# A change to a kernel

A Trainium2 kernel in raw Bass. Each change is traced through the code before it is run; then its result is given, and at the end why.

## The reference

~~~python
import numpy as np
import jax
import jax.numpy as jnp
def _softmax(x, axis=-1):
    return jax.nn.softmax(x, axis=axis)
def _gelu(x):
    return jax.nn.gelu(x, approximate=True)
def _silu(x):
    return jax.nn.silu(x)
def _sigmoid(x):
    return jax.nn.sigmoid(x)
def _layernorm(x, axis=-1, eps=1e-05):
    m = jnp.mean(x, axis=axis, keepdims=True)
    v = jnp.var(x, axis=axis, keepdims=True)
    return (x - m) / jnp.sqrt(v + eps)
def _scatter_add(tgt, idx, src, axis=0):
    return tgt.at[idx].add(src)
def _segment_sum(src, seg, n):
    return jax.ops.segment_sum(src, seg, n)
kernel_name = 'mk_rec_standalone_d1_rec_r8_3430cf'
def setup_inputs(seed: int=0):
    np.random.seed(seed)
    _w = jnp.asarray
    def _rec_inputs():
        import jax
        import jax.numpy as jnp
        _rk = jax.random.key(seed)
        r_state = -0.000928989 + 1.00043 * jax.random.normal(jax.random.fold_in(_rk, 1), (1024, 256), jnp.float32)
        r_token = jax.random.randint(jax.random.fold_in(_rk, 2), (1024,), 49, 31986, jnp.int32)
        return (r_state, r_token)
    r_state, r_token = _rec_inputs()
    def _L0_rec_setup():
        import jax, jax.numpy as jnp
        import numpy as np
        VOCAB = 4000
        HIDDEN = 256
        NLAYERS = 6
        BATCH = 512
        key = jax.random.key(seed)
        k1, k2, k3, k4 = jax.random.split(key, 4)
        state = jax.random.normal(k1, (BATCH, HIDDEN), dtype=jnp.float32)
        token = jax.random.randint(k2, (BATCH,), 0, VOCAB, dtype=jnp.int32)
        ih = jax.random.normal(k3, (NLAYERS, VOCAB, HIDDEN), dtype=jnp.float32) * 0.02
        hh = jax.random.normal(k4, (NLAYERS, HIDDEN, HIDDEN), dtype=jnp.float32) * 0.02
        return {'state': state, 'token': token, 'ih': ih, 'hh': hh}
    _L0_rec_all = _L0_rec_setup()
    _L0_rec_in = {k: v for k, v in _L0_rec_all.items() if k in ('ih', 'hh')}
    del _L0_rec_all
    return {'r_state': r_state, 'r_token': r_token, 'L0_rec_ih': _L0_rec_in['ih'], 'L0_rec_hh': _L0_rec_in['hh']}
def reference(r_state, r_token, L0_rec_ih, L0_rec_hh):
    import jax
    import jax.numpy as jnp
    def _L0_rec_ref(state, token, ih, hh):
        import jax, jax.numpy as jnp
        import numpy as np
        VOCAB = 4000
        HIDDEN = 256
        NLAYERS = 6
        BATCH = 512
        n_layers = ih.shape[0]
        for i in range(n_layers):
            gate = ih[i][token]
            state = jnp.tanh(state + jnp.matmul(state, hh[i]) * gate)
        return state
    y = _L0_rec_ref(r_state, r_token, L0_rec_ih, L0_rec_hh)
    return y
_drawn_inputs = setup_inputs
def setup_inputs(seed=0):
    import zlib
    import numpy as np
    out = dict(_drawn_inputs(seed))
    spreads = {}
    factors = {'L0_rec_ih': 3.854, 'L0_rec_hh': 3.835}
    for name, (base, spread) in spreads.items():
        noise = np.random.default_rng([zlib.crc32(name.encode()), seed]).standard_normal(out[name].shape)
        drawn = base * np.exp(spread * noise) if base else spread * noise
        out[name] = jnp.asarray(drawn.astype(out[name].dtype))
    for name, factor in factors.items():
        out[name] = (out[name] * factor).astype(out[name].dtype)
    return out
~~~

## The kernel

This version passes the check below.

~~~python
import concourse.bass as bass
from concourse import mybir
from contextlib import ExitStack
P = 128
BATCH = 1024
HIDDEN = 256
LAYERS = 6
VOCAB = 4000
KC = HIDDEN // P
QUARTERS = 4
LAST_QUARTER = QUARTERS - 1
QB = BATCH // QUARTERS
TILES = BATCH // P
TPQ = TILES // QUARTERS
PART_LAYERS = [4, 2]
PARTS = len(PART_LAYERS)
FIRST_LAYER = [sum(PART_LAYERS[:h]) for h in range(PARTS)]
STEPS = LAYERS * QUARTERS
LAST_LAYER = STEPS - QUARTERS
WARM_UP = 18
FIRST_SPLIT = QUARTERS
WEIGHTS_AFTER = {2: (0, 2), 3: (0, 6), 4: (1, 0), 5: (1, 2)}
DVE_LOW_STATE = [0, 1, 2, 3]
POOL_LOW_STATE = list(range(4, LAST_LAYER))
ORDER = [0, 1, 2, 4, 3] + list(range(5, STEPS))
AT = {n: k for k, n in enumerate(ORDER)}
GATHER_BEHIND = [5, 7, 9, 11, 13]
def recurrent_cells(nc, state_t, token, gate_rows, hh, out_t):
    f32, f32r = mybir.dt.float32, mybir.dt.float32r
    i32, u32 = mybir.dt.int32, mybir.dt.uint32
    ALU, ACT = mybir.AluOpType, mybir.ActivationFunctionType
    state_v = state_t.rearrange("(c p) (q b) -> q p c b", p=P, q=QUARTERS)
    out_v = out_t.rearrange("(c p) (q b) -> q p c b", p=P, q=QUARTERS)
    out_tile = out_t.rearrange("(c p) (t b) -> t p c b", p=P, t=TILES)
    w_v = hh.rearrange("l (c p) n -> l p c n", p=P)
    with ExitStack() as ctx:
        def sb(name, shape, dt):
            return ctx.enter_context(nc.sbuf_tensor(name, shape, dt))
        def sem(name):
            return ctx.enter_context(nc.semaphore(name))
        tok = sb("tok", [P, TILES], i32)
        tok_held = sb("tok_held", [P, TILES], f32)
        wrap = sb("wrap", [P, TILES], f32)
        row_of = sb("row_of", [P, TILES], i32)
        gate = [sb(f"gate{h}", [P, TILES, PART_LAYERS[h] * HIDDEN], f32) for h in range(PARTS)]
        w = sb("w", [P, LAYERS, KC, HIDDEN], f32)
        wr = sb("wr", [P, LAYERS, KC, 2, HIDDEN], f32r)
        s = sb("s", [P, QUARTERS, KC, QB], f32)
        sh = sb("sh", [P, QUARTERS, KC, QB], f32r)
        sl = sb("sl", [P, QUARTERS, KC, QB], f32r)
        pre = sb("pre", [P, QUARTERS, KC, QB], f32)
        gp = sb("gp", [P, QUARTERS, TPQ, HIDDEN], f32)
        ident = sb("ident", [P, P], f32)
        prod = [ctx.enter_context(nc.psum_tensor(f"prod{q}", [P, TPQ, HIDDEN], f32)) for q in range(QUARTERS)]
        turned = [ctx.enter_context(nc.psum_tensor(f"turned{q}", [P, KC, QB], f32)) for q in range(QUARTERS)]
        last_prod = [prod[LAST_QUARTER], prod[0]]
        last_turned = [turned[LAST_QUARTER], turned[0]]
        tok_in = sem("tok_in")
        state_in = [sem(f"state_in{q}") for q in range(QUARTERS)]
        w_in = [sem(f"w_in{l}") for l in range(LAYERS)]
        gate_in = [[sem(f"gate_in{h}_{t}") for t in range(TILES)] for h in range(PARTS)]
        ident_zero = sem("ident_zero")
        ident_ready = sem("ident_ready")
        index_step = sem("index_step")
        rows_ready = sem("rows_ready")
        wh_ready = sem("wh_ready")
        wl_ready = sem("wl_ready")
        sh_ready = sem("sh_ready")
        sl_dve = sem("sl_dve")
        sl_pool = sem("sl_pool")
        prod_ready = sem("prod_ready")
        gated = sem("gated")
        turn_ready = sem("turn_ready")
        pre_ready = sem("pre_ready")
        s_ready = sem("s_ready")
        out_done = sem("out_done")
        def wait_sh(eng, n):
            eng.wait_ge(sh_ready, AT[n - QUARTERS] + 1)
        def wait_sl(eng, n):
            made = n - QUARTERS
            if made in DVE_LOW_STATE:
                eng.wait_ge(sl_dve, DVE_LOW_STATE.index(made) + 1)
            else:
                eng.wait_ge(sl_pool, POOL_LOW_STATE.index(made) + 1)
        with nc.Block() as block:
            @block.sync
            def _(sp):
                def load_state(q):
                    sp.dma_start(s[:, q], state_v[q]).then_inc(state_in[q], 16)
                def load_weights(l):
                    sp.dma_start(w[:, l], w_v[l]).then_inc(w_in[l], 16)
                sp.dma_start(tok[:, :], token).then_inc(tok_in, 16)
                load_state(0)
                load_weights(0)
                load_state(1)
                sp.wait_ge(rows_ready, 1)
                load_state(2)
                load_weights(1)
                load_state(3)
                for l, (h, t) in WEIGHTS_AFTER.items():
                    sp.wait_ge(gate_in[h][t], 16)
                    load_weights(l)
                for q in range(QUARTERS - 1):
                    sp.wait_ge(s_ready, AT[LAST_LAYER + q] + 1)
                    sp.dma_start(out_v[q], s[:, q]).then_inc(out_done, 16)
                for t in range(TPQ):
                    sp.wait_ge(s_ready, STEPS + t)
                    sp.dma_start(out_tile[LAST_QUARTER * TPQ + t],
                                 s[:, LAST_QUARTER, :, t * P:(t + 1) * P]).then_inc(out_done, 16)
                sp.wait_ge(out_done, 16 * (QUARTERS - 1 + TPQ))
            @block.gpsimd
            def _(pool):
                nc.gpsimd.memset(ident[:, :], 0.0).then_inc(ident_zero, 1)
                pool.wait_ge(ident_zero, 1)
                nc.gpsimd.affine_select(out=ident[:, :], in_=ident[:, :], compare_op=ALU.not_equal, fill=1.0,
                                        base=0, pattern=[[-1, P]], channel_multiplier=1).then_inc(ident_ready, 1)
                def gather(h, t):
                    nc.gpsimd.indirect_dma_start(
                        gate[h][:, t], None, gate_rows[h],
                        bass.IndirectOffsetOnAxis(row_of[:, t:t + 1].bitcast(u32), 0),
                    ).then_inc(gate_in[h][t], 16)
                def low_state(n):
                    q = n % QUARTERS
                    pool.wait_ge(s_ready, AT[n] + 1)
                    nc.gpsimd.tensor_tensor(sl[:, q], s[:, q], sh[:, q].bitcast(f32), ALU.subtract).then_inc(sl_pool, 1)
                pool.wait_ge(rows_ready, 1)
                for t in range(TILES):
                    gather(0, t)
                for t in range(3):
                    gather(1, t)
                for n in POOL_LOW_STATE:
                    low_state(n)
                    if n in GATHER_BEHIND:
                        gather(1, 3 + GATHER_BEHIND.index(n))
            @block.scalar
            def _(act):
                def round_weights(l):
                    act.wait_ge(w_in[l], 16)
                    nc.scalar.copy(wr[:, l, :, 0], w[:, l]).then_inc(wh_ready, 1)
                def tanh(n):
                    q = n % QUARTERS
                    act.wait_ge(pre_ready, AT[n] + 1)
                    if n < LAST_LAYER:
                        nc.scalar.activation(sh[:, q], pre[:, q], ACT.Tanh).then_inc(sh_ready, 1)
                    nc.scalar.activation(s[:, q], pre[:, q], ACT.Tanh).then_inc(s_ready, 1)
                round_weights(1)
                for n in ORDER[:-1]:
                    tanh(n)
                    if n in (1, 5, 9, 13):
                        round_weights((n + 7) // QUARTERS)
                q = LAST_QUARTER
                for t in range(TPQ):
                    act.wait_ge(pre_ready, STEPS + t)
                    at = slice(t * P, (t + 1) * P)
                    nc.scalar.activation(s[:, q, :, at], pre[:, q, :, at], ACT.Tanh).then_inc(s_ready, 1)
            @block.vector
            def _(dve):
                dve.wait_ge(tok_in, 16)
                nc.vector.tensor_scalar(tok_held[:, :], tok[:, :], -float(VOCAB), float(VOCAB - 1), ALU.max, ALU.min).then_inc(index_step, 1)
                dve.wait_ge(index_step, 1)
                nc.vector.tensor_scalar(wrap[:, :], tok_held[:, :], 0.0, float(VOCAB), ALU.is_lt, ALU.mult).then_inc(index_step, 1)
                dve.wait_ge(index_step, 2)
                nc.vector.tensor_tensor(row_of[:, :], tok_held[:, :], wrap[:, :], ALU.add).then_inc(rows_ready, 1)
                def low_weights(l):
                    dve.wait_ge(wh_ready, l)
                    nc.vector.tensor_tensor(wr[:, l, :, 1], w[:, l], wr[:, l, :, 0].bitcast(f32), ALU.subtract).then_inc(wl_ready, 1)
                def low_state(n):
                    q = n % QUARTERS
                    dve.wait_ge(s_ready, AT[n] + 1)
                    nc.vector.tensor_tensor(sl[:, q], s[:, q], sh[:, q].bitcast(f32), ALU.subtract).then_inc(sl_dve, 1)
                def gates_of(n, t):
                    l, q = divmod(n, QUARTERS)
                    h = max(h for h in range(PARTS) if FIRST_LAYER[h] <= l)
                    at = (l - FIRST_LAYER[h]) * HIDDEN
                    return h, gate[h][:, q * TPQ + t[0]:q * TPQ + t[-1] + 1, at:at + HIDDEN]
                def gating(n):
                    q = n % QUARTERS
                    h, gates = gates_of(n, range(TPQ))
                    dve.wait_ge(prod_ready, AT[n] + 1)
                    for t in range(TPQ):
                        dve.wait_ge(gate_in[h][q * TPQ + t], 16)
                    nc.vector.tensor_tensor(gp[:, q], prod[q][:, :, :], gates, ALU.mult).then_inc(gated, 1)
                def sum_up(n):
                    q = n % QUARTERS
                    dve.wait_ge(turn_ready, AT[n] + 1)
                    nc.vector.tensor_tensor(pre[:, q], turned[q][:, :, :], s[:, q], ALU.add).then_inc(pre_ready, 1)
                gating(0)
                low_weights(1)
                sum_up(0)
                gating(1)
                low_state(0)
                sum_up(1)
                gating(2)
                gating(4)
                sum_up(2)
                low_state(1)
                low_weights(2)
                gating(3)
                sum_up(4)
                low_state(2)
                gating(5)
                sum_up(3)
                sum_up(5)
                low_state(3)
                gating(6)
                for n in range(7, STEPS - 1):
                    gating(n)
                    if n in (9, 13, 17):
                        low_weights((n + 3) // QUARTERS)
                    sum_up(n - 1)
                q, n = LAST_QUARTER, STEPS - 1
                for t in range(TPQ):
                    h, gates = gates_of(n, [t])
                    dve.wait_ge(prod_ready, STEPS + t)
                    nc.vector.tensor_tensor(gp[:, q, t:t + 1], last_prod[t][:, t:t + 1, :], gates, ALU.mult).then_inc(gated, 1)
                    if t == 0:
                        sum_up(n - 1)
                for t in range(TPQ):
                    at = slice(t * P, (t + 1) * P)
                    dve.wait_ge(turn_ready, STEPS + t)
                    nc.vector.tensor_tensor(pre[:, q, :, at], last_turned[t][:, :, at], s[:, q, :, at], ALU.add).then_inc(pre_ready, 1)
            @block.tensor
            def _(pe):
                def plain(n):
                    l, q = divmod(n, QUARTERS)
                    pe.wait_ge(w_in[l], 16)
                    pe.wait_ge(state_in[q], 16)
                    for t in range(TPQ):
                        for c in range(KC):
                            last = nc.tensor.matmul(prod[q][:, t, :], s[:, q, c, t * P:(t + 1) * P], w[:, l, c, :],
                                                    start=c == 0, stop=c == KC - 1)
                    last.then_inc(prod_ready, 1)
                def high(n, tiles, banks):
                    l, q = divmod(n, QUARTERS)
                    pe.wait_ge(wl_ready, l)
                    wait_sh(pe, n)
                    for half in range(2):
                        for t in tiles:
                            for c in range(KC):
                                nc.tensor.matmul(banks[t][:, t, :], sh[:, q, c, t * P:(t + 1) * P], wr[:, l, c, half],
                                                 start=half == 0 and c == 0 and t == tiles[0], stop=False,
                                                 skip_group_check=True)
                def low(n, tiles, banks):
                    l, q = divmod(n, QUARTERS)
                    wait_sl(pe, n)
                    for t in tiles:
                        for c in range(KC):
                            last = nc.tensor.matmul(banks[t][:, t, :], sl[:, q, c, t * P:(t + 1) * P], wr[:, l, c, 0],
                                                    start=False, stop=c == KC - 1, skip_group_check=True)
                    last.then_inc(prod_ready, 1)
                def turns(n, tiles, banks):
                    q = n % QUARTERS
                    for t in tiles:
                        for c in range(KC):
                            last = nc.tensor.transpose(banks[t][:, c, t * P:(t + 1) * P],
                                                       gp[:, q, t, c * P:(c + 1) * P], ident[:, :])
                    last.then_inc(turn_ready, 1)
                def turn(n):
                    pe.wait_ge(gated, AT[n] + 1)
                    turns(n, range(TPQ), [turned[n % QUARTERS]] * TPQ)
                def product(n):
                    high(n, range(TPQ), [prod[n % QUARTERS]] * TPQ)
                    low(n, range(TPQ), [prod[n % QUARTERS]] * TPQ)
                pe.wait_ge(ident_ready, 1)
                for _ in range(WARM_UP):
                    nc.tensor.transpose(turned[0][:, 0, 0:P], ident[:, :], ident[:, :])
                plain(0)
                plain(1)
                turn(0)
                plain(2)
                high(4, range(TPQ), [prod[0]] * TPQ)
                turn(1)
                low(4, range(TPQ), [prod[0]] * TPQ)
                plain(3)
                turn(2)
                turn(4)
                product(5)
                turn(3)
                high(6, range(TPQ), [prod[2]] * TPQ)
                turn(5)
                low(6, range(TPQ), [prod[2]] * TPQ)
                for n in range(7, STEPS - 1):
                    product(n)
                    turn(n - 1)
                n, q = STEPS - 1, LAST_QUARTER
                for t in range(TPQ):
                    if t == 1:
                        pe.wait_ge(gated, AT[LAST_LAYER] + 1)
                    high(n, [t], last_prod)
                    low(n, [t], last_prod)
                    if t == 0:
                        turn(n - 1)
                for t in range(TPQ):
                    pe.wait_ge(gated, STEPS + t)
                    if t == 1:
                        pe.wait_ge(pre_ready, AT[LAST_LAYER] + 1)
                    turns(n, [t], last_turned)
def kernel(r_state, r_token, L0_rec_ih, L0_rec_hh):
    import numpy as _np
    import concourse.bacc as _bacc
    from concourse import mybir as _mybir
    from concourse.bass_utils import run_bass_kernel_spmd as _run
    ih = _np.asarray(L0_rec_ih).transpose(1, 0, 2)
    arrays = {
        "state_t": _np.ascontiguousarray(_np.asarray(r_state).T),
        "token": _np.ascontiguousarray(_np.asarray(r_token).reshape(TILES, P).T),
        "hh": _np.ascontiguousarray(_np.asarray(L0_rec_hh)),
    }
    for h, l in enumerate(FIRST_LAYER):
        arrays[f"gates{h}"] = _np.ascontiguousarray(ih[:, l:l + PART_LAYERS[h]]).reshape(VOCAB, -1)
    nc = _bacc.Bacc("TRN2", target_bir_lowering=False, num_devices=1)
    dram = {n: nc.dram_tensor(f"{n}_dram", a.shape, _mybir.dt.from_np(a.dtype), kind="ExternalInput").ap() for n, a in arrays.items()}
    out_t = nc.dram_tensor("out_t_dram", (HIDDEN, BATCH), _mybir.dt.float32, kind="ExternalOutput").ap()
    recurrent_cells(nc, dram["state_t"], dram["token"], [dram[f"gates{h}"] for h in range(PARTS)], dram["hh"], out_t)
    r = _run(nc, [{f"{n}_dram": a for n, a in arrays.items()}], core_ids=[0])
    return _np.ascontiguousarray(r.results[0]["out_t_dram"].T)
~~~

## The check

Each version is built for the chip and then run in the instruction-level simulator with its race detector on. The run must end, and the outputs must be finite and agree with the reference within bounds. A version can fail by a data race, a semaphore race, a deadlock, NaN or inf, wrong values, a read of memory that it has not written, or a refusal by the build. The simulator fills memory that was never written with NaN and refuses most reads of bytes that still belong to an earlier tile.

## Change 1, to the kernel above

~~~diff
--- before.py
+++ after.py
@@ -12,23 +12,27 @@
 QB = BATCH // QUARTERS
 TILES = BATCH // P
 TPQ = TILES // QUARTERS
-PART_LAYERS = [4, 2]
+PART_LAYERS = [6]
 PARTS = len(PART_LAYERS)
 FIRST_LAYER = [sum(PART_LAYERS[:h]) for h in range(PARTS)]
 STEPS = LAYERS * QUARTERS
 LAST_LAYER = STEPS - QUARTERS
-WARM_UP = 18
-FIRST_SPLIT = QUARTERS
-WEIGHTS_AFTER = {2: (0, 2), 3: (0, 6), 4: (1, 0), 5: (1, 2)}
+WARM_UP = 8
+THIRDS = 3
+THIRD = LAYERS * HIDDEN // THIRDS
+DVE_FILLS = [(0, 0, 1), (0, 1, 1), (2, 0, 1), (0, 2, 2), (2, 2, 2), (0, 4, 2)]
+ACT_FILLS = [(1, 0, 1), (1, 1, 1), (2, 1, 1), (1, 2, 2), (1, 4, 2), (2, 4, 2)]
+DMA_FILLS = [6, 7]
 DVE_LOW_STATE = [0, 1, 2, 3]
-POOL_LOW_STATE = list(range(4, LAST_LAYER))
-ORDER = [0, 1, 2, 4, 3] + list(range(5, STEPS))
-AT = {n: k for k, n in enumerate(ORDER)}
-GATHER_BEHIND = [5, 7, 9, 11, 13]
+POOL_LOW_STATE = [4, 5, 6, 8, 7] + list(range(9, LAST_LAYER))
+DVE_LOW_WEIGHTS = [1, 2]
+POOL_LOW_WEIGHTS = {5: 3, 9: 4, 13: 5}
+ROUND_BEHIND = {0: 2, 4: 3, 8: 4, 12: 5}
 def recurrent_cells(nc, state_t, token, gate_rows, hh, out_t):
     f32, f32r = mybir.dt.float32, mybir.dt.float32r
     i32, u32 = mybir.dt.int32, mybir.dt.uint32
     ALU, ACT = mybir.AluOpType, mybir.ActivationFunctionType
+    table = gate_rows[0]
     state_v = state_t.rearrange("(c p) (q b) -> q p c b", p=P, q=QUARTERS)
     out_v = out_t.rearrange("(c p) (q b) -> q p c b", p=P, q=QUARTERS)
     out_tile = out_t.rearrange("(c p) (t b) -> t p c b", p=P, t=TILES)
@@ -38,11 +42,15 @@
             return ctx.enter_context(nc.sbuf_tensor(name, shape, dt))
         def sem(name):
             return ctx.enter_context(nc.semaphore(name))
+        def quarter_sems(name):
+            return [sem(f"{name}{q}") for q in range(QUARTERS)]
         tok = sb("tok", [P, TILES], i32)
         tok_held = sb("tok_held", [P, TILES], f32)
         wrap = sb("wrap", [P, TILES], f32)
         row_of = sb("row_of", [P, TILES], i32)
-        gate = [sb(f"gate{h}", [P, TILES, PART_LAYERS[h] * HIDDEN], f32) for h in range(PARTS)]
+        last_row = sb("last_row", [1, LAYERS * HIDDEN], f32)
+        ones = sb("ones", [1, P], f32)
+        gate = sb("gate", [P, TILES, LAYERS * HIDDEN], f32)
         w = sb("w", [P, LAYERS, KC, HIDDEN], f32)
         wr = sb("wr", [P, LAYERS, KC, 2, HIDDEN], f32r)
         s = sb("s", [P, QUARTERS, KC, QB], f32)
@@ -53,35 +61,44 @@
         ident = sb("ident", [P, P], f32)
         prod = [ctx.enter_context(nc.psum_tensor(f"prod{q}", [P, TPQ, HIDDEN], f32)) for q in range(QUARTERS)]
         turned = [ctx.enter_context(nc.psum_tensor(f"turned{q}", [P, KC, QB], f32)) for q in range(QUARTERS)]
+        spread = [turned[1 + i].rearrange("p c b -> p (c b)") for i in range(THIRDS)]
         last_prod = [prod[LAST_QUARTER], prod[0]]
         last_turned = [turned[LAST_QUARTER], turned[0]]
         tok_in = sem("tok_in")
-        state_in = [sem(f"state_in{q}") for q in range(QUARTERS)]
+        row_in = sem("row_in")
+        state_in = quarter_sems("state_in")
         w_in = [sem(f"w_in{l}") for l in range(LAYERS)]
-        gate_in = [[sem(f"gate_in{h}_{t}") for t in range(TILES)] for h in range(PARTS)]
+        gate_in = [sem(f"gate_in{t}") for t in range(TILES)]
+        fill_in = {t: sem(f"fill_in{t}") for t in DMA_FILLS}
         ident_zero = sem("ident_zero")
         ident_ready = sem("ident_ready")
+        ones_ready = sem("ones_ready")
         index_step = sem("index_step")
         rows_ready = sem("rows_ready")
+        spread_ready = sem("spread_ready")
+        filled_dve = sem("filled_dve")
+        filled_act = sem("filled_act")
         wh_ready = sem("wh_ready")
-        wl_ready = sem("wl_ready")
-        sh_ready = sem("sh_ready")
-        sl_dve = sem("sl_dve")
-        sl_pool = sem("sl_pool")
-        prod_ready = sem("prod_ready")
-        gated = sem("gated")
-        turn_ready = sem("turn_ready")
-        pre_ready = sem("pre_ready")
-        s_ready = sem("s_ready")
+        wl_dve = sem("wl_dve")
+        wl_pool = sem("wl_pool")
+        prod_ready = quarter_sems("prod_ready")
+        gated = quarter_sems("gated")
+        turn_ready = quarter_sems("turn_ready")
+        pre_ready = quarter_sems("pre_ready")
+        sh_ready = quarter_sems("sh_ready")
+        s_ready = quarter_sems("s_ready")
+        sl_dve = quarter_sems("sl_dve")
+        sl_pool = quarter_sems("sl_pool")
+        end_prod = sem("end_prod")
+        end_gated = sem("end_gated")
+        end_turn = sem("end_turn")
+        end_pre = sem("end_pre")
+        end_s = sem("end_s")
         out_done = sem("out_done")
-        def wait_sh(eng, n):
-            eng.wait_ge(sh_ready, AT[n - QUARTERS] + 1)
-        def wait_sl(eng, n):
-            made = n - QUARTERS
-            if made in DVE_LOW_STATE:
-                eng.wait_ge(sl_dve, DVE_LOW_STATE.index(made) + 1)
-            else:
-                eng.wait_ge(sl_pool, POOL_LOW_STATE.index(made) + 1)
+        def done(n):
+            return n // QUARTERS + 1
+        def fills_of(t, fills):
+            return max(i + 1 for i, (_, first, count) in enumerate(fills) if first <= t < first + count)
         with nc.Block() as block:
             @block.sync
             def _(sp):
@@ -90,21 +107,21 @@
                 def load_weights(l):
                     sp.dma_start(w[:, l], w_v[l]).then_inc(w_in[l], 16)
                 sp.dma_start(tok[:, :], token).then_inc(tok_in, 16)
-                load_state(0)
-                load_weights(0)
-                load_state(1)
-                sp.wait_ge(rows_ready, 1)
-                load_state(2)
+                for q in range(QUARTERS):
+                    load_state(q)
                 load_weights(1)
-                load_state(3)
-                for l, (h, t) in WEIGHTS_AFTER.items():
-                    sp.wait_ge(gate_in[h][t], 16)
+                for t in DMA_FILLS:
+                    sp.dma_start(gate[:, t], table[VOCAB - 1:VOCAB, :].to_broadcast([P, LAYERS * HIDDEN])).then_inc(fill_in[t], 16)
+                for l in range(2, LAYERS):
                     load_weights(l)
                 for q in range(QUARTERS - 1):
-                    sp.wait_ge(s_ready, AT[LAST_LAYER + q] + 1)
+                    sp.wait_ge(s_ready[q], LAYERS)
                     sp.dma_start(out_v[q], s[:, q]).then_inc(out_done, 16)
                 for t in range(TPQ):
-                    sp.wait_ge(s_ready, STEPS + t)
+                    if t == 0:
+                        sp.wait_ge(s_ready[LAST_QUARTER], LAYERS)
+                    else:
+                        sp.wait_ge(end_s, t)
                     sp.dma_start(out_tile[LAST_QUARTER * TPQ + t],
                                  s[:, LAST_QUARTER, :, t * P:(t + 1) * P]).then_inc(out_done, 16)
                 sp.wait_ge(out_done, 16 * (QUARTERS - 1 + TPQ))
@@ -114,76 +131,95 @@
                 pool.wait_ge(ident_zero, 1)
                 nc.gpsimd.affine_select(out=ident[:, :], in_=ident[:, :], compare_op=ALU.not_equal, fill=1.0,
                                         base=0, pattern=[[-1, P]], channel_multiplier=1).then_inc(ident_ready, 1)
-                def gather(h, t):
+                def gather(t):
+                    if t in DMA_FILLS:
+                        pool.wait_ge(fill_in[t], 16)
+                    else:
+                        pool.wait_ge(filled_dve, fills_of(t, DVE_FILLS))
+                        pool.wait_ge(filled_act, fills_of(t, ACT_FILLS))
                     nc.gpsimd.indirect_dma_start(
-                        gate[h][:, t], None, gate_rows[h],
+                        gate[:, t], None, table,
                         bass.IndirectOffsetOnAxis(row_of[:, t:t + 1].bitcast(u32), 0),
-                    ).then_inc(gate_in[h][t], 16)
+                        bounds_check=VOCAB - 2, oob_is_err=False,
+                    ).then_inc(gate_in[t], 16)
                 def low_state(n):
                     q = n % QUARTERS
-                    pool.wait_ge(s_ready, AT[n] + 1)
-                    nc.gpsimd.tensor_tensor(sl[:, q], s[:, q], sh[:, q].bitcast(f32), ALU.subtract).then_inc(sl_pool, 1)
+                    pool.wait_ge(s_ready[q], done(n))
+                    nc.gpsimd.tensor_tensor(sl[:, q], s[:, q], sh[:, q].bitcast(f32), ALU.subtract).then_inc(sl_pool[q], 1)
+                def low_weights(l):
+                    pool.wait_ge(wh_ready, l)
+                    nc.gpsimd.tensor_tensor(wr[:, l, :, 1], w[:, l], wr[:, l, :, 0].bitcast(f32), ALU.subtract).then_inc(wl_pool, 1)
                 pool.wait_ge(rows_ready, 1)
                 for t in range(TILES):
-                    gather(0, t)
-                for t in range(3):
-                    gather(1, t)
+                    gather(t)
                 for n in POOL_LOW_STATE:
                     low_state(n)
-                    if n in GATHER_BEHIND:
-                        gather(1, 3 + GATHER_BEHIND.index(n))
+                    if n in POOL_LOW_WEIGHTS:
+                        low_weights(POOL_LOW_WEIGHTS[n])
             @block.scalar
             def _(act):
+                act.dma_start(last_row[:, :], table[VOCAB - 1:VOCAB, :]).then_inc(row_in, 16)
+                act.dma_start(w[:, 0], w_v[0]).then_inc(w_in[0], 16)
+                def fill(i, t, count):
+                    act.wait_ge(spread_ready, i + 1)
+                    nc.scalar.copy(gate[:, t:t + count, i * THIRD:(i + 1) * THIRD],
+                                   spread[i].unsqueeze(1).to_broadcast([P, count, THIRD])).then_inc(filled_act, 1)
                 def round_weights(l):
                     act.wait_ge(w_in[l], 16)
                     nc.scalar.copy(wr[:, l, :, 0], w[:, l]).then_inc(wh_ready, 1)
                 def tanh(n):
                     q = n % QUARTERS
-                    act.wait_ge(pre_ready, AT[n] + 1)
+                    act.wait_ge(pre_ready[q], done(n))
                     if n < LAST_LAYER:
-                        nc.scalar.activation(sh[:, q], pre[:, q], ACT.Tanh).then_inc(sh_ready, 1)
-                    nc.scalar.activation(s[:, q], pre[:, q], ACT.Tanh).then_inc(s_ready, 1)
+                        nc.scalar.activation(sh[:, q], pre[:, q], ACT.Tanh).then_inc(sh_ready[q], 1)
+                    nc.scalar.activation(s[:, q], pre[:, q], ACT.Tanh).then_inc(s_ready[q], 1)
+                for i, t, count in ACT_FILLS:
+                    fill(i, t, count)
                 round_weights(1)
-                for n in ORDER[:-1]:
+                for n in [0, 1, 2, 4, 3, 5, 6, 8, 7] + list(range(9, STEPS - 1)):
                     tanh(n)
-                    if n in (1, 5, 9, 13):
-                        round_weights((n + 7) // QUARTERS)
+                    if n in ROUND_BEHIND:
+                        round_weights(ROUND_BEHIND[n])
                 q = LAST_QUARTER
-                for t in range(TPQ):
-                    act.wait_ge(pre_ready, STEPS + t)
-                    at = slice(t * P, (t + 1) * P)
-                    nc.scalar.activation(s[:, q, :, at], pre[:, q, :, at], ACT.Tanh).then_inc(s_ready, 1)
+                act.wait_ge(pre_ready[q], LAYERS)
+                nc.scalar.activation(s[:, q, :, 0:P], pre[:, q, :, 0:P], ACT.Tanh).then_inc(s_ready[q], 1)
+                act.wait_ge(end_pre, 1)
+                nc.scalar.activation(s[:, q, :, P:QB], pre[:, q, :, P:QB], ACT.Tanh).then_inc(end_s, 1)
             @block.vector
             def _(dve):
+                nc.vector.memset(ones[:, :], 1.0).then_inc(ones_ready, 1)
                 dve.wait_ge(tok_in, 16)
                 nc.vector.tensor_scalar(tok_held[:, :], tok[:, :], -float(VOCAB), float(VOCAB - 1), ALU.max, ALU.min).then_inc(index_step, 1)
                 dve.wait_ge(index_step, 1)
                 nc.vector.tensor_scalar(wrap[:, :], tok_held[:, :], 0.0, float(VOCAB), ALU.is_lt, ALU.mult).then_inc(index_step, 1)
                 dve.wait_ge(index_step, 2)
                 nc.vector.tensor_tensor(row_of[:, :], tok_held[:, :], wrap[:, :], ALU.add).then_inc(rows_ready, 1)
+                def fill(i, t, count):
+                    dve.wait_ge(spread_ready, i + 1)
+                    nc.vector.tensor_copy(gate[:, t:t + count, i * THIRD:(i + 1) * THIRD],
+                                          spread[i].unsqueeze(1).to_broadcast([P, count, THIRD])).then_inc(filled_dve, 1)
                 def low_weights(l):
                     dve.wait_ge(wh_ready, l)
-                    nc.vector.tensor_tensor(wr[:, l, :, 1], w[:, l], wr[:, l, :, 0].bitcast(f32), ALU.subtract).then_inc(wl_ready, 1)
+                    nc.vector.tensor_tensor(wr[:, l, :, 1], w[:, l], wr[:, l, :, 0].bitcast(f32), ALU.subtract).then_inc(wl_dve, 1)
                 def low_state(n):
                     q = n % QUARTERS
-                    dve.wait_ge(s_ready, AT[n] + 1)
-                    nc.vector.tensor_tensor(sl[:, q], s[:, q], sh[:, q].bitcast(f32), ALU.subtract).then_inc(sl_dve, 1)
-                def gates_of(n, t):
+                    dve.wait_ge(s_ready[q], done(n))
+                    nc.vector.tensor_tensor(sl[:, q], s[:, q], sh[:, q].bitcast(f32), ALU.subtract).then_inc(sl_dve[q], 1)
+                def gates_of(n, first, count):
                     l, q = divmod(n, QUARTERS)
-                    h = max(h for h in range(PARTS) if FIRST_LAYER[h] <= l)
-                    at = (l - FIRST_LAYER[h]) * HIDDEN
-                    return h, gate[h][:, q * TPQ + t[0]:q * TPQ + t[-1] + 1, at:at + HIDDEN]
+                    return gate[:, q * TPQ + first:q * TPQ + first + count, l * HIDDEN:(l + 1) * HIDDEN]
                 def gating(n):
                     q = n % QUARTERS
-                    h, gates = gates_of(n, range(TPQ))
-                    dve.wait_ge(prod_ready, AT[n] + 1)
+                    dve.wait_ge(prod_ready[q], done(n))
                     for t in range(TPQ):
-                        dve.wait_ge(gate_in[h][q * TPQ + t], 16)
-                    nc.vector.tensor_tensor(gp[:, q], prod[q][:, :, :], gates, ALU.mult).then_inc(gated, 1)
+                        dve.wait_ge(gate_in[q * TPQ + t], 16)
+                    nc.vector.tensor_tensor(gp[:, q], prod[q][:, :, :], gates_of(n, 0, TPQ), ALU.mult).then_inc(gated[q], 1)
                 def sum_up(n):
                     q = n % QUARTERS
-                    dve.wait_ge(turn_ready, AT[n] + 1)
-                    nc.vector.tensor_tensor(pre[:, q], turned[q][:, :, :], s[:, q], ALU.add).then_inc(pre_ready, 1)
+                    dve.wait_ge(turn_ready[q], done(n))
+                    nc.vector.tensor_tensor(pre[:, q], turned[q][:, :, :], s[:, q], ALU.add).then_inc(pre_ready[q], 1)
+                for i, t, count in DVE_FILLS:
+                    fill(i, t, count)
                 gating(0)
                 low_weights(1)
                 sum_up(0)
@@ -192,33 +228,36 @@
                 sum_up(1)
                 gating(2)
                 gating(4)
+                low_state(1)
                 sum_up(2)
-                low_state(1)
                 low_weights(2)
+                low_state(2)
                 gating(3)
                 sum_up(4)
-                low_state(2)
                 gating(5)
                 sum_up(3)
                 sum_up(5)
                 low_state(3)
                 gating(6)
-                for n in range(7, STEPS - 1):
+                gating(8)
+                sum_up(6)
+                gating(7)
+                sum_up(8)
+                gating(9)
+                sum_up(7)
+                for n in range(10, STEPS - 1):
                     gating(n)
-                    if n in (9, 13, 17):
-                        low_weights((n + 3) // QUARTERS)
                     sum_up(n - 1)
                 q, n = LAST_QUARTER, STEPS - 1
-                for t in range(TPQ):
-                    h, gates = gates_of(n, [t])
-                    dve.wait_ge(prod_ready, STEPS + t)
-                    nc.vector.tensor_tensor(gp[:, q, t:t + 1], last_prod[t][:, t:t + 1, :], gates, ALU.mult).then_inc(gated, 1)
-                    if t == 0:
-                        sum_up(n - 1)
-                for t in range(TPQ):
-                    at = slice(t * P, (t + 1) * P)
-                    dve.wait_ge(turn_ready, STEPS + t)
-                    nc.vector.tensor_tensor(pre[:, q, :, at], last_turned[t][:, :, at], s[:, q, :, at], ALU.add).then_inc(pre_ready, 1)
+                dve.wait_ge(prod_ready[q], LAYERS)
+                nc.vector.tensor_tensor(gp[:, q, 0:1], last_prod[0][:, 0:1, :], gates_of(n, 0, 1), ALU.mult).then_inc(gated[q], 1)
+                sum_up(n - 1)
+                dve.wait_ge(end_prod, 1)
+                nc.vector.tensor_tensor(gp[:, q, 1:2], last_prod[1][:, 1:2, :], gates_of(n, 1, 1), ALU.mult).then_inc(end_gated, 1)
+                dve.wait_ge(turn_ready[q], LAYERS)
+                nc.vector.tensor_tensor(pre[:, q, :, 0:P], last_turned[0][:, :, 0:P], s[:, q, :, 0:P], ALU.add).then_inc(pre_ready[q], 1)
+                dve.wait_ge(end_turn, 1)
+                nc.vector.tensor_tensor(pre[:, q, :, P:QB], last_turned[1][:, :, P:QB], s[:, q, :, P:QB], ALU.add).then_inc(end_pre, 1)
             @block.tensor
             def _(pe):
                 def plain(n):
@@ -229,72 +268,95 @@
                         for c in range(KC):
                             last = nc.tensor.matmul(prod[q][:, t, :], s[:, q, c, t * P:(t + 1) * P], w[:, l, c, :],
                                                     start=c == 0, stop=c == KC - 1)
-                    last.then_inc(prod_ready, 1)
+                    last.then_inc(prod_ready[q], 1)
+                def wait_low_weights(l):
+                    if l in DVE_LOW_WEIGHTS:
+                        pe.wait_ge(wl_dve, l)
+                    else:
+                        pe.wait_ge(wl_pool, l - len(DVE_LOW_WEIGHTS))
+                def wait_low_state(n):
+                    q = n % QUARTERS
+                    if n in DVE_LOW_STATE:
+                        pe.wait_ge(sl_dve[q], done(n))
+                    else:
+                        pe.wait_ge(sl_pool[q], done(n) - 1)
                 def high(n, tiles, banks):
                     l, q = divmod(n, QUARTERS)
-                    pe.wait_ge(wl_ready, l)
-                    wait_sh(pe, n)
+                    wait_low_weights(l)
+                    pe.wait_ge(sh_ready[q], l)
                     for half in range(2):
                         for t in tiles:
                             for c in range(KC):
                                 nc.tensor.matmul(banks[t][:, t, :], sh[:, q, c, t * P:(t + 1) * P], wr[:, l, c, half],
                                                  start=half == 0 and c == 0 and t == tiles[0], stop=False,
                                                  skip_group_check=True)
-                def low(n, tiles, banks):
+                def low(n, tiles, banks, ready):
                     l, q = divmod(n, QUARTERS)
-                    wait_sl(pe, n)
+                    wait_low_state(n - QUARTERS)
                     for t in tiles:
                         for c in range(KC):
                             last = nc.tensor.matmul(banks[t][:, t, :], sl[:, q, c, t * P:(t + 1) * P], wr[:, l, c, 0],
                                                     start=False, stop=c == KC - 1, skip_group_check=True)
-                    last.then_inc(prod_ready, 1)
-                def turns(n, tiles, banks):
+                    last.then_inc(ready, 1)
+                def turns(n, tiles, banks, ready):
                     q = n % QUARTERS
                     for t in tiles:
                         for c in range(KC):
                             last = nc.tensor.transpose(banks[t][:, c, t * P:(t + 1) * P],
                                                        gp[:, q, t, c * P:(c + 1) * P], ident[:, :])
-                    last.then_inc(turn_ready, 1)
+                    last.then_inc(ready, 1)
                 def turn(n):
-                    pe.wait_ge(gated, AT[n] + 1)
-                    turns(n, range(TPQ), [turned[n % QUARTERS]] * TPQ)
+                    q = n % QUARTERS
+                    pe.wait_ge(gated[q], done(n))
+                    turns(n, range(TPQ), [turned[q]] * TPQ, turn_ready[q])
                 def product(n):
-                    high(n, range(TPQ), [prod[n % QUARTERS]] * TPQ)
-                    low(n, range(TPQ), [prod[n % QUARTERS]] * TPQ)
+                    q = n % QUARTERS
+                    high(n, range(TPQ), [prod[q]] * TPQ)
+                    low(n, range(TPQ), [prod[q]] * TPQ, prod_ready[q])
                 pe.wait_ge(ident_ready, 1)
                 for _ in range(WARM_UP):
                     nc.tensor.transpose(turned[0][:, 0, 0:P], ident[:, :], ident[:, :])
+                pe.wait_ge(ones_ready, 1)
+                pe.wait_ge(row_in, 16)
+                for i in range(THIRDS):
+                    nc.tensor.matmul(spread[i], ones[:, :], last_row[:, i * THIRD:(i + 1) * THIRD],
+                                     start=True, stop=True).then_inc(spread_ready, 1)
                 plain(0)
                 plain(1)
+                plain(2)
                 turn(0)
-                plain(2)
-                high(4, range(TPQ), [prod[0]] * TPQ)
+                plain(3)
+                pe.wait_ge(filled_dve, len(DVE_FILLS))
+                pe.wait_ge(filled_act, len(ACT_FILLS))
                 turn(1)
-                low(4, range(TPQ), [prod[0]] * TPQ)
-                plain(3)
+                product(4)
                 turn(2)
+                product(5)
                 turn(4)
-                product(5)
+                product(6)
                 turn(3)
-                high(6, range(TPQ), [prod[2]] * TPQ)
                 turn(5)
-                low(6, range(TPQ), [prod[2]] * TPQ)
-                for n in range(7, STEPS - 1):
+                product(8)
+                turn(6)
+                product(7)
+                turn(8)
+                product(9)
+                turn(7)
+                for n in range(10, STEPS - 1):
                     product(n)
                     turn(n - 1)
                 n, q = STEPS - 1, LAST_QUARTER
-                for t in range(TPQ):
-                    if t == 1:
-                        pe.wait_ge(gated, AT[LAST_LAYER] + 1)
-                    high(n, [t], last_prod)
-                    low(n, [t], last_prod)
-                    if t == 0:
-                        turn(n - 1)
-                for t in range(TPQ):
-                    pe.wait_ge(gated, STEPS + t)
-                    if t == 1:
-                        pe.wait_ge(pre_ready, AT[LAST_LAYER] + 1)
-                    turns(n, [t], last_turned)
+                high(n, [0], last_prod)
+                low(n, [0], last_prod, prod_ready[q])
+                turn(n - 1)
+                pe.wait_ge(gated[0], LAYERS)
+                high(n, [1], last_prod)
+                low(n, [1], last_prod, end_prod)
+                pe.wait_ge(gated[q], LAYERS)
+                turns(n, [0], last_turned, turn_ready[q])
+                pe.wait_ge(end_gated, 1)
+                pe.wait_ge(pre_ready[0], LAYERS)
+                turns(n, [1], last_turned, end_turn)
 def kernel(r_state, r_token, L0_rec_ih, L0_rec_hh):
     import numpy as _np
     import concourse.bacc as _bacc
~~~

### Trace

1. Hunks in order.
 - Constants: one gate part of 6 layers, eight warm-ups, the fill lists, new low-state and low-weight orders.
 - Buffers: `last_row` [1,1536], `ones` [1,128], one `gate` [128,8,1536], `spread` views of `turned[1..3]`.
 - Semaphores: per-quarter counters, `end_*`, `fill_in`, `filled_*`, `wl_dve`, `wl_pool`.
 - SP: state, weights 1, two broadcast fills of `gate[:,6]` and `gate[:,7]`, weights 2 to 5, new output waits.
 - Pool: eight gathers with `bounds_check=VOCAB - 2`, low states, low weights 3 to 5.
 - ACT: two loads, six fills, new tanh order, split end.
 - DVE: `ones`, six fills, new order, split end.
 - PE: three spread matmuls, new order, split end.

2. Space. `gate` is 8*1536*4 = 49152 B, equal to the old pair. `last_row` adds 6144 B and `ones` adds 512 B. The whole is about 134 KB per partition, far under the limit. PSUM stays at eight 2 KiB tensors, one bank each. Semaphores come to 71 of the 256 on the core, of which some are reserved.

3. Are the spread operands legal? `ones[:, :]` is [1,128] (K=1, M=128) and `last_row[:, i*512:(i+1)*512]` is [1,512], both fp32 at partition 0. The output is [128,512] fp32, exactly one bank. PE waits `ones_ready` 1 and `row_in` 16 first. `start=True` overwrites the bank. The product is 1.0 times the row, so every partition receives the last table row.

4. Do the fills cover tiles 0 to 5?
 - t=0: thirds 0 (DVE), 1 (ACT), 2 (DVE).
 - t=1: 0 (DVE), 1 (ACT), 2 (ACT).
 - t=2,3: 0 and 2 (DVE), 1 (ACT).
 - t=4,5: 0 (DVE), 1 and 2 (ACT).
 
 `fills_of` on DVE gives 3, 2, 5, 5, 6, 6; on ACT it gives 1, 3, 4, 4, 6, 6. Each is the last relevant fill of a single in-order engine. Tiles 6 and 7 wait `fill_in[t]` 16. Every byte is written before its gather.

5. Does skipping indices above 3998 change values? `row_of` lies in 0..3999, since tokens are held to 3999 and are positive. Only row 3999 is skipped, and the filled bytes are `table[VOCAB - 1]`, which is that row. The gather DMA is issued after the fill's completion, so the two writes are ordered. `gating` waits both `gate_in` entries of its quarter.

6. Do two engines meet in a bank during the fills? DVE reads `turned[1]` (third 0) and `turned[3]` (third 2). ACT reads `turned[2]` (third 1) and `turned[3]` (third 2). DVE's third fill `(2, 0, 1)` and ACT's third fill `(2, 1, 1)` both wait only `spread_ready` 3, so nothing orders these reads of one bank. The Trainium skill's PSUM page says that such a ScalarE read with a VectorE read raises a collision on silicon. Both accesses are reads, so no byte order is violated. Whether the simulator's detector counts two reads is not printed. This place stays open.

7. PE writes against those readers: the spread matmul i=2 writes bank 3 while `turned[1]` is read, which is another bank. `turn(0)` uses `turned[0]`. `turn(1)` follows `filled_dve` 6 and `filled_act` 6, so no transpose lands on a bank still being read.

8. First trips, tested for deadlock.
 - DVE's `gating(0)` follows its fills and needs plain(0), gathers 0 and 1, and ACT fills 1 to 3. None of them needs DVE work issued after its own fills.
 - `low_weights(1)` needs `wh_ready` 1, made after the ACT fills.
 - PE turn(0) and turn(1) feed sum_up(0) and sum_up(1).
 - `low_state(0)` precedes sum_up(1); product(4) then has `wl_dve` 1, `sh_ready[0]` 1 and `sl_dve[0]` 1.
 - gating(4) follows product(4). `low_state(1)` needs tanh(1), which sits behind round_weights(2). sum_up(2) gets turn(2) after product(4).
 - product(5) uses `low_state(1)`, then turn(4). product(6) uses `low_state(2)`, issued before gating(3). turn(3) and turn(5) serve sum_up(3) and sum_up(5).

9. Middle trips.
 - product(8) needs `wl_dve` 2 and `sl_pool[0]` 1, since done(4)-1 = 1; Pool's first low state is 4.
 - turn(6) needs gating(6), which DVE issues before gating(8).
 - product(7) uses `sl_dve[3]` 1. turn(8), product(9) and turn(7) match DVE's sum_up(8), gating(9), sum_up(7).
 - product(9) needs `sl_pool[1]` 1 from low_state(5).
 - Pool then takes weights 3 with `wh_ready` 3, made behind tanh(4).
 - product(12) needs `wl_pool` 1 and `sl_pool[0]` 2 from low_state(8).
 - product(16) needs `wl_pool` 2, after state 9. product(20) needs 3, after state 13, whose `wh_ready` 5 follows tanh(12).
 
 The cycle never closes.

10. Reuse. `gp[q]` is rewritten by gating(n+4), which needs product(n+4); PE issues turn(n) earlier, for example turn(5) before product(9) and turn(7) before product(11). `prod[q]` is rewritten only after turn(n) has waited for `gated[q]`. `turned[q]` is rewritten after product(n+4) waited for `sh_ready[q]`, hence after sum_up(n). The low-state reads of `sh` and `s` are held by the low-state wait in front of `low`, and PE's reads of `sh` and `sl` by the chain from `prod_ready` through `gated`, `turn_ready` and `pre_ready` to `s_ready`. Pool's first write of `sl[0]` follows `s_ready[0]` 2, which lies behind PE's low(4).

11. Accumulation. `high` starts one group per bank; tile 1's columns find clear bits and overwrite. For the end, `tiles=[1]` starts afresh in `prod[0]` after `gated[0]` 6, from gating(20).

12. The last trip. `prod_ready[3]`, `gated[3]`, `turn_ready[3]` and `pre_ready[3]` each have five increments from n=3,7,11,15,19 and one from n=23, giving 6. `s_ready[3]` likewise reaches 6. The second half uses `end_*` at 1. DVE reads `prod[3]` while PE writes `prod[0]`, separate banks. `turns(n, [1])` into `turned[0]` waits `pre_ready[0]` 6, so sum_up(20) has read it. Output waits are `s_ready[q]` 6 and `end_s` 1, and `out_done` totals 80 over five stores.

13. Semaphore producers: every compute counter belongs to one engine, and each load or fill DMA has its own semaphore. `w_in[0]` is now raised by ACT's DMA only. No counter can be met by a different set of increments.

14. Weighing. Values, order and progress all hold on the printed lines. The riskiest new access is the unordered pair of reads of `turned[3]` by `fill` on DVE and ACT. It would be a bank conflict if reads against reads are checked. As a memory race it has no writer, and the later writer is held by `pe.wait_ge(filled_dve, len(DVE_FILLS))` and its ACT twin. The forecast leans towards a pass, with the bank conflict as the main alternative.

Verdict before the run: it passes the check (chance of passing: 60 in 100).

### Result

The version failed with a data race.

~~~text
PsumBankConflict: PSUM bank conflict (core 0): Activation READ(turned3) and the earlier DVE READ(turned3) both use PSUM bank 7, partitions 0-31, and nothing orders them: the earlier instruction is DVE instruction #9 and engine Activation is only synchronized with DVE instructions through #1.
Prior Instruction I-273 : DVE TensorCopy wait:S[spread_ready]>=3 out=[dt.float32@gate_set+4096:[[12288, 128], [1536, 2], [1, 512]]] in=[dt.float32@turned3_set:[[512, 128], [0, 2], [1, 512]]]  update:S[filled_dve]++1
Current Instruction I-168 : ACT TensorCopy wait:S[spread_ready]>=3 out=[dt.float32@gate_set+2560:[[12288, 128], [1, 512]]] in=[dt.float32@turned3_set:[[512, 128], [1, 512]]]  update:S[filled_act]++1
~~~

## Trying a fix

Step 6 found this fault: DVE instruction #9 is fill `(2, 0, 1)` and the Activation read is `(2, 1, 1)`, both of `turned3`, bank 7. The later third-2 pairs share it. Giving every third-2 fill to DVE leaves each bank one reader and needs no wait.

~~~diff
--- before.py
+++ after.py
@@ -21,6 +21,6 @@
 THIRDS = 3
 THIRD = LAYERS * HIDDEN // THIRDS
-DVE_FILLS = [(0, 0, 1), (0, 1, 1), (2, 0, 1), (0, 2, 2), (2, 2, 2), (0, 4, 2)]
-ACT_FILLS = [(1, 0, 1), (1, 1, 1), (2, 1, 1), (1, 2, 2), (1, 4, 2), (2, 4, 2)]
+DVE_FILLS = [(0, 0, 1), (2, 0, 1), (0, 1, 1), (2, 1, 1), (0, 2, 2), (2, 2, 2), (0, 4, 2), (2, 4, 2)]
+ACT_FILLS = [(1, 0, 1), (1, 1, 1), (1, 2, 2), (1, 4, 2)]
 DMA_FILLS = [6, 7]
 DVE_LOW_STATE = [0, 1, 2, 3]
~~~

DVE now reads only `turned1` and `turned3`, and ACT only `turned2`, so no bank has two readers. `fills_of` gives 2, 4, 6, 6, 8, 8 on DVE and 1, 2, 3, 3, 4, 4 on ACT, and PE waits for lengths 8 and 4. All three thirds of tiles 0 to 5 stay covered. The remaining risk is a second fault hidden behind the first, in the bounded gathers or the new semaphores; the recount found none. Chance of passing: 84 in 100.

The patched version passed the check.

The run confirms that the conflict is gone; the patched version was not run on a chip. The patch cures it but gives up sharing the third-2 fills: DVE now fills twelve tile-thirds and ACT six. DVE #9 was not `(2, 0, 1)`: offset 4096 with two tiles is `(2, 2, 2)`. "Each bank one reader" holds for the fills alone, as `sum_up` later has DVE read `turned[2]`, behind the `filled_act` wait.

## Why change 1 failed

The deciding rule is in the message and in the Trainium skill's PSUM page: two engines on one bank and quadrant conflict, reads against reads included.

The earlier kernel was safe because ACT there never reads PSUM; tanh reads `pre` in SBUF.

A chip would be harmed if the reads overlap: the page measured error 1004 and mostly wrong reader data for overlapping ScalarE and VectorE reads. This kernel was not run there.

The trace in hindsight. Step 6 found the shared bank and quoted the measured collision, then left it open with "Whether the simulator's detector counts two reads is not printed". The check lists a data race among its failures without naming PSUM banks, and the result reports this bank conflict as one. Step 14 discounted it with "As a memory race it has no writer", which applies byte-race reasoning to a rule about banks.

What showed it before the run: both lists hold entries starting with 2, and both `fill` functions wait on the same PE counter with no wait between DVE and ACT. Step 6's pair is unordered too, so its example was valid, though the message reports a later DVE fill.

Step 7 misnames a bank: the spread matmul i=2 writes `turned[3]`, which the message places in bank 7, not bank 3. Its conclusion that this is another bank than `turned[1]` still holds.

To carry over. When work that reads a PSUM tile is divided between ScalarE and VectorE, list the banks each engine reads. Any bank and quadrant on both lists needs an ordering wait, even if neither engine writes it.
